# Projection order between the convolutions and the gates, and the SiLU delays, retimed in the Mamba chunk timetable

A Trainium2 kernel in raw Bass, reviewed for correctness before it was run.

## The reference

~~~python
import numpy as np
import jax
import jax.numpy as jnp
def _softmax(x, axis=-1):
    return jax.nn.softmax(x, axis=axis)
def _gelu(x):
    return jax.nn.gelu(x, approximate=True)
def _silu(x):
    return jax.nn.silu(x)
def _sigmoid(x):
    return jax.nn.sigmoid(x)
def _layernorm(x, axis=-1, eps=1e-05):
    m = jnp.mean(x, axis=axis, keepdims=True)
    v = jnp.var(x, axis=axis, keepdims=True)
    return (x - m) / jnp.sqrt(v + eps)
def _scatter_add(tgt, idx, src, axis=0):
    return tgt.at[idx].add(src)
def _segment_sum(src, seg, n):
    return jax.ops.segment_sum(src, seg, n)
kernel_name = 'mk_sandwich_d1_jaxref_r2_cdaef4'
def setup_inputs(seed: int=0):
    np.random.seed(seed)
    _w = jnp.asarray
    def _L0_attn_setup():
        import jax, jax.numpy as jnp
        import numpy as np
        N_LAYERS = 2
        D_MODEL = 512
        EXPAND = 2
        D_INNER = EXPAND * D_MODEL
        D_STATE = 16
        D_CONV = 4
        DT_RANK = (D_MODEL + 15) // 16
        BATCH = 2
        SEQ = 512
        def _mamba_block(x, W_in, w_c, b_c, W_x, W_dt, b_dt, A_log, Dp, W_out):
            xz = jnp.einsum('bld,ed->ble', x, W_in)
            xc, z = jnp.split(xz, 2, axis=-1)
            xc = xc.transpose(0, 2, 1)
            xc = jax.lax.conv_general_dilated(xc, w_c, window_strides=(1,), padding=[(D_CONV - 1, 0)], dimension_numbers=('NCH', 'OIH', 'NCH'), feature_group_count=D_INNER) + b_c[None, :, None]
            u = jax.nn.silu(xc).transpose(0, 2, 1)
            x_dbl = jnp.einsum('bld,ed->ble', u, W_x)
            dt, Bm, Cm = jnp.split(x_dbl, [DT_RANK, DT_RANK + D_STATE], axis=-1)
            delta = jax.nn.softplus(jnp.einsum('blr,dr->bld', dt, W_dt) + b_dt)
            A = -jnp.exp(A_log)
            dA = jnp.exp(jnp.einsum('bld,dn->bldn', delta, A))
            dBu = jnp.einsum('bld,bln,bld->bldn', delta, Bm, u)
            def step(h, inp):
                dA_t, dBu_t, C_t = inp
                h = dA_t * h + dBu_t
                return (h, jnp.einsum('bdn,bn->bd', h, C_t))
            h0 = jnp.zeros((x.shape[0], D_INNER, D_STATE), x.dtype)
            _, ys = jax.lax.scan(step, h0, (dA.transpose(1, 0, 2, 3), dBu.transpose(1, 0, 2, 3), Cm.transpose(1, 0, 2)))
            y = ys.transpose(1, 0, 2) + u * Dp
            y = y * jax.nn.silu(z)
            return jnp.einsum('bld,od->blo', y, W_out)
        def _forward(x, in_proj_w, conv_w, conv_b, x_proj_w, dt_proj_w, dt_proj_b, A_log, D, out_proj_w):
            residual = x
            for i in range(N_LAYERS):
                x = _mamba_block(x, in_proj_w[i], conv_w[i], conv_b[i], x_proj_w[i], dt_proj_w[i], dt_proj_b[i], A_log[i], D[i], out_proj_w[i])
            return x + residual
        key = jax.random.key(seed)
        ks = jax.random.split(key, 8)
        x = jax.random.normal(ks[0], (BATCH, SEQ, D_MODEL), jnp.float32)
        in_proj_w = jax.random.normal(ks[1], (N_LAYERS, 2 * D_INNER, D_MODEL), jnp.float32) * 0.02
        conv_w = jax.random.normal(ks[2], (N_LAYERS, D_INNER, 1, D_CONV), jnp.float32) * 0.2
        conv_b = jnp.zeros((N_LAYERS, D_INNER), jnp.float32)
        x_proj_w = jax.random.normal(ks[3], (N_LAYERS, DT_RANK + 2 * D_STATE, D_INNER), jnp.float32) * 0.02
        dt_proj_w = jax.random.normal(ks[4], (N_LAYERS, D_INNER, DT_RANK), jnp.float32) * 0.1
        dt_proj_b = jnp.full((N_LAYERS, D_INNER), float(np.log(np.expm1(0.01))), jnp.float32)
        A_log = jnp.tile(jnp.log(jnp.arange(1, D_STATE + 1, dtype=jnp.float32))[None, None, :], (N_LAYERS, D_INNER, 1))
        D = jnp.ones((N_LAYERS, D_INNER), jnp.float32)
        out_proj_w = jax.random.normal(ks[5], (N_LAYERS, D_MODEL, D_INNER), jnp.float32) * 0.02
        return {'x': x, 'in_proj_w': in_proj_w, 'conv_w': conv_w, 'conv_b': conv_b, 'x_proj_w': x_proj_w, 'dt_proj_w': dt_proj_w, 'dt_proj_b': dt_proj_b, 'A_log': A_log, 'D': D, 'out_proj_w': out_proj_w}
    _L0_attn_in = _L0_attn_setup()
    def _L0_ffn_setup():
        import jax, jax.numpy as jnp
        import numpy as np
        LN_EPS = 1e-05
        NORM_EPS = 1e-12
        def _layernorm(x, gamma, beta):
            mu = x.mean(axis=-1, keepdims=True)
            var = ((x - mu) ** 2).mean(axis=-1, keepdims=True)
            return (x - mu) * jax.lax.rsqrt(var + LN_EPS) * gamma + beta
        def _l2norm(x, axis):
            n = jnp.sqrt((x ** 2).sum(axis=axis, keepdims=True))
            return x / jnp.maximum(n, NORM_EPS)
        key = jax.random.key(seed)
        ks = jax.random.split(key, 4)
        B, N, D, E, S, H = (64, 128, 512, 16, 16, 128)
        x = jax.random.normal(ks[0], (B, N, D), dtype=jnp.float32)
        mu = jax.random.normal(ks[1], (D, E, S), dtype=jnp.float32) / np.sqrt(D)
        w1 = jax.random.normal(ks[2], (E, D, H), dtype=jnp.float32) * np.sqrt(2.0 / D)
        w2 = jax.random.normal(ks[3], (E, H, D), dtype=jnp.float32) * np.sqrt(2.0 / (H + D))
        return {'x': x, 'ln_gamma': jnp.ones((D,), jnp.float32), 'ln_beta': jnp.zeros((D,), jnp.float32), 'mu': mu, 'scale': jnp.ones((1,), jnp.float32), 'w1': w1, 'b1': jnp.zeros((E, H), jnp.float32), 'w2': w2, 'b2': jnp.zeros((E, D), jnp.float32)}
    _L0_ffn_in = _L0_ffn_setup()
    _d = {'L0_attn_x': _L0_attn_in['x'], 'L0_attn_in_proj_w': _L0_attn_in['in_proj_w'], 'L0_attn_conv_w': _L0_attn_in['conv_w'], 'L0_attn_conv_b': _L0_attn_in['conv_b'], 'L0_attn_x_proj_w': _L0_attn_in['x_proj_w'], 'L0_attn_dt_proj_w': _L0_attn_in['dt_proj_w'], 'L0_attn_dt_proj_b': _L0_attn_in['dt_proj_b'], 'L0_attn_A_log': _L0_attn_in['A_log'], 'L0_attn_D': _L0_attn_in['D'], 'L0_attn_out_proj_w': _L0_attn_in['out_proj_w'], 'L0_ffn_ln_gamma': _L0_ffn_in['ln_gamma'], 'L0_ffn_ln_beta': _L0_ffn_in['ln_beta'], 'L0_ffn_mu': _L0_ffn_in['mu'], 'L0_ffn_scale': _L0_ffn_in['scale'], 'L0_ffn_w1': _L0_ffn_in['w1'], 'L0_ffn_b1': _L0_ffn_in['b1'], 'L0_ffn_w2': _L0_ffn_in['w2'], 'L0_ffn_b2': _L0_ffn_in['b2']}
    _x0 = _d['L0_attn_x']
    _d['L0_attn_x'] = jax.random.normal(jax.random.fold_in(jax.random.key(seed), 1), (1, 8192, 512), dtype=_x0.dtype)
    del _x0
    return _d
def reference(L0_attn_x, L0_attn_in_proj_w, L0_attn_conv_w, L0_attn_conv_b, L0_attn_x_proj_w, L0_attn_dt_proj_w, L0_attn_dt_proj_b, L0_attn_A_log, L0_attn_D, L0_attn_out_proj_w, L0_ffn_ln_gamma, L0_ffn_ln_beta, L0_ffn_mu, L0_ffn_scale, L0_ffn_w1, L0_ffn_b1, L0_ffn_w2, L0_ffn_b2):
    def _L0_attn_ref(x, in_proj_w, conv_w, conv_b, x_proj_w, dt_proj_w, dt_proj_b, A_log, D, out_proj_w):
        import jax, jax.numpy as jnp
        import numpy as np
        N_LAYERS = 2
        D_MODEL = 512
        EXPAND = 2
        D_INNER = EXPAND * D_MODEL
        D_STATE = 16
        D_CONV = 4
        DT_RANK = (D_MODEL + 15) // 16
        BATCH = 2
        SEQ = 512
        def _mamba_block(x, W_in, w_c, b_c, W_x, W_dt, b_dt, A_log, Dp, W_out):
            xz = jnp.einsum('bld,ed->ble', x, W_in)
            xc, z = jnp.split(xz, 2, axis=-1)
            xc = xc.transpose(0, 2, 1)
            xc = jax.lax.conv_general_dilated(xc, w_c, window_strides=(1,), padding=[(D_CONV - 1, 0)], dimension_numbers=('NCH', 'OIH', 'NCH'), feature_group_count=D_INNER) + b_c[None, :, None]
            u = jax.nn.silu(xc).transpose(0, 2, 1)
            x_dbl = jnp.einsum('bld,ed->ble', u, W_x)
            dt, Bm, Cm = jnp.split(x_dbl, [DT_RANK, DT_RANK + D_STATE], axis=-1)
            delta = jax.nn.softplus(jnp.einsum('blr,dr->bld', dt, W_dt) + b_dt)
            A = -jnp.exp(A_log)
            dA = jnp.exp(jnp.einsum('bld,dn->bldn', delta, A))
            dBu = jnp.einsum('bld,bln,bld->bldn', delta, Bm, u)
            def step(h, inp):
                dA_t, dBu_t, C_t = inp
                h = dA_t * h + dBu_t
                return (h, jnp.einsum('bdn,bn->bd', h, C_t))
            h0 = jnp.zeros((x.shape[0], D_INNER, D_STATE), x.dtype)
            _, ys = jax.lax.scan(step, h0, (dA.transpose(1, 0, 2, 3), dBu.transpose(1, 0, 2, 3), Cm.transpose(1, 0, 2)))
            y = ys.transpose(1, 0, 2) + u * Dp
            y = y * jax.nn.silu(z)
            return jnp.einsum('bld,od->blo', y, W_out)
        def _forward(x, in_proj_w, conv_w, conv_b, x_proj_w, dt_proj_w, dt_proj_b, A_log, D, out_proj_w):
            residual = x
            for i in range(N_LAYERS):
                x = _mamba_block(x, in_proj_w[i], conv_w[i], conv_b[i], x_proj_w[i], dt_proj_w[i], dt_proj_b[i], A_log[i], D[i], out_proj_w[i])
            return x + residual
        return _forward(x, in_proj_w, conv_w, conv_b, x_proj_w, dt_proj_w, dt_proj_b, A_log, D, out_proj_w)
    def _L0_ffn_ref(x, ln_gamma, ln_beta, mu, scale, w1, b1, w2, b2):
        import jax, jax.numpy as jnp
        import numpy as np
        LN_EPS = 1e-05
        NORM_EPS = 1e-12
        def _layernorm(x, gamma, beta):
            mu = x.mean(axis=-1, keepdims=True)
            var = ((x - mu) ** 2).mean(axis=-1, keepdims=True)
            return (x - mu) * jax.lax.rsqrt(var + LN_EPS) * gamma + beta
        def _l2norm(x, axis):
            n = jnp.sqrt((x ** 2).sum(axis=axis, keepdims=True))
            return x / jnp.maximum(n, NORM_EPS)
        B, N, D = x.shape
        _, E, S = mu.shape
        xn = _layernorm(x, ln_gamma, ln_beta)
        x_unit = _l2norm(xn, axis=-1)
        mu_unit = _l2norm(mu, axis=0)
        logits = jnp.einsum('bnd,des->bnes', x_unit * scale, mu_unit)
        dispatch = jax.nn.softmax(logits, axis=1)
        combine = jax.nn.softmax(logits.reshape(B, N, E * S), axis=-1).reshape(B, N, E, S)
        slot_in = jnp.einsum('bnd,bnes->besd', xn, dispatch)
        h = jax.nn.gelu(jnp.einsum('besd,edh->besh', slot_in, w1) + b1[None, :, None, :], approximate=False)
        slot_out = jnp.einsum('besh,ehd->besd', h, w2) + b2[None, :, None, :]
        out = jnp.einsum('besd,bnes->bnd', slot_out, combine)
        return out
    x = L0_attn_x
    x = x + _layernorm(_L0_attn_ref(_layernorm(x, axis=-1), L0_attn_in_proj_w, L0_attn_conv_w, L0_attn_conv_b, L0_attn_x_proj_w, L0_attn_dt_proj_w, L0_attn_dt_proj_b, L0_attn_A_log, L0_attn_D, L0_attn_out_proj_w), axis=-1)
    x = x + _layernorm(_L0_ffn_ref(_layernorm(x, axis=-1), L0_ffn_ln_gamma, L0_ffn_ln_beta, L0_ffn_mu, L0_ffn_scale, L0_ffn_w1, L0_ffn_b1, L0_ffn_w2, L0_ffn_b2), axis=-1)
    return x
_drawn_inputs = setup_inputs
def setup_inputs(seed=0):
    import zlib
    import numpy as np
    out = dict(_drawn_inputs(seed))
    spreads = {'L0_attn_conv_b': (0.0, 0.1),
     'L0_attn_dt_proj_b': (-4.600165843963623, 0.2),
     'L0_attn_D': (1.0, 0.2),
     'L0_ffn_ln_gamma': (1.0, 0.2),
     'L0_ffn_ln_beta': (0.0, 0.1),
     'L0_ffn_b1': (0.0, 0.1),
     'L0_ffn_b2': (0.0, 0.1)}
    factors = {}
    for name, (base, spread) in spreads.items():
        noise = np.random.default_rng([zlib.crc32(name.encode()), seed]).standard_normal(out[name].shape)
        drawn = base * np.exp(spread * noise) if base else spread * noise
        out[name] = jnp.asarray(drawn.astype(out[name].dtype))
    for name, factor in factors.items():
        out[name] = (out[name] * factor).astype(out[name].dtype)
    return out
~~~

## The kernel before

This version passed the check below.

Parts that the change does not touch are left out, as marked.

~~~python
from contextlib import ExitStack
import concourse.bass as bass
from concourse import mybir
ALU = mybir.AluOpType
ACT = mybir.ActivationFunctionType
AX_X = mybir.AxisListType.X
F32 = mybir.dt.float32
P = 128
D_MODEL = 512
D_INNER = 1024
STATES = 16
TAPS = 4
RANK = 32
SEQ = 8192
LAYERS = 2
T = 512
J = T // P
NC = SEQ // T
KD = D_MODEL // P
NB = D_INNER // P
HB = NB // 2
GROUPS = 2 * STATES
SCANS = GROUPS * HB
XD = RANK + 2 * STATES
PAR = STATES + TAPS + 3
LN_EPS = 1e-5
NORM_EPS = 1e-12
EXPERTS = 16
SLOTS = 256
HID = 128
RING = 2
ORDER = [('conv_half', 0, 0), ('conv_half', 1, 0), ('delta', 4, 0), ('conv', 0, 8), ('conv_half', 2, 0), ('delta',
         5, 0), ('conv', 1, 0), ('conv_half', 3, 0), ('delta', 6, 0), ('conv', 2, 0), ('delta', 7, 0), ('conv_half',
         4, 0), ('conv', 3, 0), ('conv_half', 5, 0), ('conv', 4, 0), ('conv_half', 6, 0), ('conv', 5, 0),
         ('conv_half', 7, 0), ('conv', 6, 0), ('conv', 7, 0), ('norm', 0, 0), ('out', 0, 0), ('norm', 1, 8), ('norm', 2, 0),
         ('x_proj', 0, 0), ('norm', 3, 0), ('turn_c', 0, 0), ('out', 1, 0), ('delta_next', 0, 0),
         ('delta_next', 1, 0), ('out', 2, 0), ('delta_next', 2, 0), ('delta_next', 3, 4), ('out', 3, 0), ('gate', 0,
         4), ('gate', 1, 0), ('gate', 2, 0), ('gate', 3, 0), ('gate', 4, 0), ('gate', 5, 0), ('gate', 6, 0),
         ('gate', 7, 0)]
PRODUCTS = {"delta": 1, "conv_half": KD, "conv": TAPS, "out": NB, "x_proj": NB, "delta_next": 1, "turn_c": 1, "gate": KD, "norm": 1}
SLOTS_BODY = GROUPS * HB
PAIRS = SLOTS_BODY // 2
TAKE_LAG, TAPS_LEAD, XDBL_LAG, CONV_LAG, PROD_LAG = 3, 2, 3, 3, 2
TAKE_LATER = {('out', 0): -1, ('gate', 0): 1, ('gate', 2): 2, ('delta_next', 0): -1, ('conv', 5): -1, ('delta', 5): -1}
SILU_LATER = (4, 4, 1, 1)
V_SUM_AT = (10, 10, 10, 10, 10, 10, 10, 9, 9, 9, 10, 10, 10, 10, 10, 9)
JOIN_AT = (41, 72)
W_AT = {13: ('sum', 2), 16: ('product', 2), 20: ('sum', 3), 23: ('product', 3), 47: ('sum_next', 0), 51:
        ('product_next', 0), 55: ('sum_next', 1), 59: ('product_next', 1)}
HEAD_AT = {24: ('exponent', 1), 28: ('state', 1), 56: ('exponent_next', 0), 61: ('state_next', 0)}
HEAD_EXP_AT = {51: ('exp', 1), 117: ('exp_next', 0)}
BFIRST_AT = 24
NORM_SLOTS = (10, 11, 13, 14, 20, 22, 25, 27, 28, 30, 31, 51, 52, 53, 56)
NORM_STEPS = [("sum", j) for j in range(J)] + [("mean", 0)] + [("square", j) for j in range(J)] + [("log", 0), ("rstd", 0)] + [
              ("scale", j) for j in range(J)]
NORM_AT = dict(zip(NORM_SLOTS, NORM_STEPS))
BIAS_AT = 22
NORM_AHEAD = 2
NOT_FIRST = ("out",)
NOT_LAST = ("conv_half", "conv", "x_proj", "delta_next", "turn_c")
Y_AT = ((116, 118, 122, 124), (20, 28, 36, 44))
DIAG_AT = {106: (0, 0), 110: (0, 1), 119: (0, 2), 121: (0, 3), 12: (1, 0), 17: (1, 1), 26: (1, 2), 34: (1, 3)}
U_LOAD_AT = {25: [(0, 0)], 26: [(0, 1)], 30: [(0, 2)], 31: [(0, 3)], 3: [(1, 0)], 4: [(1, 1)], 7: [(1, 2)], 9: [(1, 3)]}
U_STORE_AT = {12: 0, 18: 1}
TURNS = 2
SUM_LAG = 1
H_RING = 3
B_RING = 2
DEC_RING = 4
BU_RING = 3
def turn_tiles():
    order, carried = [[] for _ in range(SLOTS_BODY)], []
    for s in range(SLOTS_BODY):
        k, j = divmod(s - SUM_LAG, J)
        order[s].append(("state", (k - 1) % GROUPS, j))
        if k < 1:
            carried.append(order[s][-1])
        for hf in range(2):
            if s in Y_AT[hf]:
                order[s].append(("y", hf, Y_AT[hf].index(s)))
                if hf == 1:
                    carried.append(order[s][-1])
    return order, carried
TURN_AT, CARRIED = turn_tiles()
WEIGHT = {"x_proj": 1.1, "delta": 1.25, "delta_next": 1.25, "turn_c": 0.5, "norm": 0.5, "state": 0.55, "y": 1.6}
def timetable():
    room = [-sum(WEIGHT[tile[0]] for tile in tiles_at) for tiles_at in TURN_AT]
    whole = sum(PRODUCTS[kind] * WEIGHT.get(kind, 1.0) for kind, _, _ in ORDER) - sum(room)
    room = [r + whole / (SLOTS_BODY - 3) for r in room]
    slot, left, end_of = 0, room[0], {}
    work, take = [[] for _ in range(SLOTS_BODY)], [[] for _ in range(2 * SLOTS_BODY)]
    for i, (kind, x, earliest) in enumerate(ORDER):
        if kind == "conv":
            earliest = max(earliest, end_of["conv_half", x] + CONV_LAG + TAKE_LATER.get(("conv_half", x), 0))
        if kind == "x_proj":
            earliest = end_of["conv", NB - 1] + TAKE_LATER.get(("conv", NB - 1), 0) + TAKE_LAG + SILU_LATER[1] + 4
        if kind in ("turn_c", "delta_next"):
            earliest = end_of["x_proj", 0] + XDBL_LAG + TAKE_LATER.get(("x_proj", 0), 0)
        slots = []
        for q in range(PRODUCTS[kind]):
            while left < WEIGHT.get(kind, 1.0) / 2 or slot < earliest:
                slot += 1
                left = min(left, 1.0) + room[slot]
            slots.append(slot)
            left -= WEIGHT.get(kind, 1.0)
        for at in sorted(set(slots)):
            lo = slots.index(at)
            work[at].append((kind, x, i, lo, lo + slots.count(at)))
        end = end_of[kind, x] = slots[-1]
        late = end + TAKE_LAG + TAKE_LATER.get((kind, x), 0)
        if kind == "conv_half":
            take[late - TAPS_LEAD].append(("taps", x, i))
        take[late].append((kind, x, i))
        if kind.startswith("delta") and x % 2 == 1:
            for q, part in enumerate(("exp", "ln")):
                take[late + 1 + q].append((part + kind[5:], x // 2, i))
        if kind == "conv" and x % HB == HB - 1:
            take[late + SILU_LATER[x // HB]].append(("silu_u", x // HB, i))
        if kind == "gate" and x % HB == HB - 1:
            take[late + SILU_LATER[2 + x // HB]].append(("silu_z", x // HB, i))
    return work, take, end_of
WORK, TAKE, END_OF = timetable()
def tiles(first, last, norms):
    kept = [i for i, (kind, _, _) in enumerate(ORDER)
            if not (first and kind in NOT_FIRST or last and kind in NOT_LAST or kind == "norm" and not norms)]
    return {i: n for n, i in enumerate(kept)}, len(kept)
PROJ_PROLOGUE = NB + 1 + 1 + HB + NORM_AHEAD * KD
V_AT = (0, 3)
HALF_Q = STATES // 2
V_BUFFER = (0, 1, 2, 1, 2, 1, 2, 1, 2, 1, 0, 1, 0, 1, 0, 1)
def by_act(tile):
    return tile[0] == "state" and tile[2] == V_AT[tile[1] % 2]
def emptied_before(q):
    old = max(o for o in range(-len(V_BUFFER), q) if V_BUFFER[o] == V_BUFFER[q])
    pair = old % len(V_BUFFER)
    return ("join", pair // HALF_Q) if pair % HALF_Q == 0 else ("pair", pair), old < 0
V_TAKE = [[] for _ in range(SLOTS_BODY)]
for slot, tiles_at in enumerate(TURN_AT):
    V_TAKE[min(slot + PROD_LAG, SLOTS_BODY - 1)].extend(tile for tile in tiles_at if by_act(tile))
HALF_C = STATES // 2
C_AT = (108, 10)
class Turns:
    def __init__(self, order):
        self.order = order
        self.index = {t: i for i, t in enumerate(self.order)}
        self.by_dve, self.by_act, dve, act = {}, {}, 0, 0
        for t in self.order:
            self.by_dve[t], self.by_act[t] = dve, act
            if by_act(t):
                act += 1
            else:
                dve += 1
        self.n_dve, self.n_act = dve, act
        self.before, self.at_end = {}, [None] * TURNS
        for t in self.order:
            self.before[t], self.at_end[BANK[t]] = self.at_end[BANK[t]], t
def sums():
    at, carried = [[] for _ in range(PAIRS)], []
    for q in range(GROUPS // 2):
        mine = [(4 * q + V_SUM_AT[q], ("pair", q))] if q % HALF_Q else []
        if q % HALF_Q == HALF_Q - 1:
            mine.append((JOIN_AT[q // HALF_Q], ("join", q // HALF_Q)))
        for p, op in mine:
            at[p % PAIRS].append(op)
            if p >= PAIRS:
                carried.append(op)
    return at, carried
SUM_AT, SUMS_CARRIED = sums()
SUMS = [op for at in SUM_AT for op in at]
SUMS_FIRST = [op for op in SUMS if op not in SUMS_CARRIED]
EVERY = [tile for slot in TURN_AT for tile in slot]
BANK = {tile: i % TURNS for i, tile in enumerate(EVERY)}
ALL_TURNS, FIRST_TURNS, END_TURNS = Turns(EVERY), Turns([tile for tile in EVERY if tile not in CARRIED]), Turns(CARRIED)
TURN_TILES, TURN_FIRST = len(ALL_TURNS.order), len(FIRST_TURNS.order)
C_SCAN, C_HS, C_BU, C_XC, C_Z, C_Y, C_W, C_PROJ, C_TURN, C_PROD, C_DEC = 8, H_RING, PAIRS, NB, 2, NB, NB, 8, 8, 8, SLOTS_BODY
class Kind:
    def __init__(self, layer, at_start=False, at_end=False, over=False, norms=False):
        self.layer = layer
        self.first, self.last = at_start and layer == 0, at_end and layer == LAYERS - 1
        self.enters, self.leaves = at_start and layer > 0, at_end and layer < LAYERS - 1
        self.layer_before = layer - self.enters
        self.layer_next = layer + self.leaves
        self.norms = norms
        self.place, self.n_tiles = tiles(self.first, self.last, norms)
        self.turns = FIRST_TURNS if self.first else END_TURNS if over else ALL_TURNS
        self.sums = SUMS_FIRST if self.first else SUMS_CARRIED if over else SUMS
    def has(self, what):
        return not (self.first and what in NOT_FIRST or self.last and what in NOT_LAST or what == "norm" and not self.norms)
def all_chunks(eng, run):
    for layer in range(LAYERS):
        start, end = layer * NC, layer * NC + NC - 1
        run(start, Kind(layer, at_start=True, norms=layer == 0))
        for G in range(start + 1, end):
            run(G, Kind(layer, norms=G + NORM_AHEAD < NC))
        run(end, Kind(layer, at_end=True))
PROJ_BASE = [PROJ_PROLOGUE]
all_chunks(None, lambda G, kind: PROJ_BASE.append(PROJ_BASE[G] + kind.n_tiles))
def proj_base(G, kind):
    return PROJ_BASE[G]
def turn_base(G, kind):
    return 0 if kind.first else G * TURN_TILES + (TURN_FIRST - TURN_TILES)
def dve_base(G, kind):
    return 0 if kind.first else G * ALL_TURNS.n_dve + (FIRST_TURNS.n_dve - ALL_TURNS.n_dve)
def act_base(G, kind):
    return 0 if kind.first else G * ALL_TURNS.n_act + (FIRST_TURNS.n_act - ALL_TURNS.n_act)
def sum_base(G, kind):
    return 0 if kind.first else G * len(SUMS) + (len(SUMS_FIRST) - len(SUMS))
def mamba_stack(nc, ctx, d, rstd, nmr):
    def sb(name, shape):
        return ctx.enter_context(nc.sbuf_tensor(name, shape, F32))
    def ps(name, shape):
        return ctx.enter_context(nc.psum_tensor(name, shape, F32))
    def sem(name):
        return ctx.enter_context(nc.semaphore(name))
    w_in = sb("w_in", [P, KD, 2 * D_INNER])
    w_out = sb("w_out", [P, NB, D_MODEL])
    w_x = sb("w_x", [P, NB, XD])
    w_dt = sb("w_dt", [XD + 1, D_INNER])
    par = sb("par", [P, PAR, NB])
    neg_a = sb("neg_a", [P, STATES, NB])
    conv_diag = sb("conv_diag", [P, 2, TAPS, P])
    d_diag = sb("d_diag", [P, 2, P])
    u_back = sb("u_back", [P, 2, T])
    ident = sb("ident_m", [P, P])
    zeros = sb("zeros_m", [P, NB * 3])
    x_conv = sb("x_conv", [P, KD, T])
    x_gate = sb("x_gate", [P, KD, T])
    conv_in = sb("conv_in", [P, 2, 3 + T])
    halo = sb("halo", [P, NB, 3])
    u = sb("u", [P, NB, T])
    delta = sb("delta", [P, NB, T])
    w = sb("w", [P, NB, T])
    zy = sb("zy", [P, NB, T])
    xdbl = sb("xdbl", [P, T])
    c_next = sb("c_next", [P, J, STATES])
    c_now = sb("c_now", [P, J, STATES])
    b_rep = sb("b_rep", [P, B_RING, T])
    bu = sb("bu", [P, BU_RING, 2, T])
    h = sb("h", [P, H_RING, HB, T])
    h_last = sb("h_last", [P, GROUPS * HB])
    h_first = sb("h_first", [P, 2, STATES, HB])
    a_first = sb("a_first", [P, STATES, HB])
    b_first = sb("b_first", [P, STATES])
    prod = sb("prod", [P, 3, 2, HB * P])
    acc = sb("acc", [P, 2, J, HB * P])
# ... lines 246 to 307 left out
    G_END = LAYERS * NC
# ... lines 309 to 323 left out
    PROLOGUE_NORMED = C_PROJ + KD + NB + KD
    LAST_NORM = ORDER.index(("norm", KD - 1, 0))
    @block.sync
    def _(sp):
# ... lines 328 to 375 left out
        def load_u(G, kind, hf, b):
            X = G - hf
# ... lines 378 to 383 left out
        def body(G, kind, before_last=False):
            new = kind.layer + 1
            next_but_one = kind.layer_next if not before_last else new
            for k in range(GROUPS):
                load_b(G, k)
                if k == BFIRST_AT and not kind.last:
                    load_first(G + 1)
                if k in U_STORE_AT and kind.has("conv"):
                    store_u(G + 1, U_STORE_AT[k])
                for hf, b in U_LOAD_AT.get(k, []):
# ... lines 394 to 448 left out
    def _(pe):
        pe.wait_ge(ident_set, 2)
        def parts(out, operands, part, count):
# ... lines 452 to 454 left out
            if part[1] == count:
                mm.then_inc(proj_full, 1)
        def conv_half(out, X, layer, b, part):
            if b == 0 and part[0] == 0:
                pe.wait_ge(conv_weights_in, layer * 32 + 32)
# ... lines 460 to 463 left out
            parts(out, lambda k: (w_in[:, k, b * P:(b + 1) * P], x_conv[:, k, :]), part, KD)
        def conv(out, X, b, part):
            if part[0] == 0:
                pe.wait_ge(convin_set, X * NB + (b + 1 + C_XC))
            parts(out, lambda k: (conv_diag[:, b % 2, k, :], conv_in[:, b % 2, k:k + T]), part, TAPS)
        def x_proj(out, X, layer, part):
            if part[0] == 0:
                pe.wait_ge(xproj_weights_in, layer * 16 + 16)
# ... lines 472 to 478 left out
        def out_proj(out, ydone, layer, o, part):
# ... lines 480 to 484 left out
            else:
                parts(out, lambda b: (zy[:, b, o * P:(o + 1) * P], w_out[:, b, :]), part, NB)
        def turn_c(out, X):
            pe.wait_ge(xdbl_set, X + 1)
            for j in range(J):
# ... lines 490 to 546 left out
        for b in range(NB):
            conv_half(prologue_bank(n), X, 0, b, (0, KD))
            n += 1
        for k in range(KD):
            turn_rows(prologue_bank(n), 1, k)
            n += 1
        x_proj(prologue_bank(n), X, 0, (0, NB))
        n += 1
        turn_c(prologue_bank(n), X)
        n += 1
        for b in range(HB):
            delta_proj(prologue_bank(n), X, 0, b)
            n += 1
        def body(G, kind):
            for s in range(SLOTS_BODY):
# ... lines 562 to 564 left out
                for what, x, i, lo, hi in WORK[s]:
# ... lines 566 to 568 left out
                    if what == "delta":
                        delta_proj(out, G, kind.layer, x)
                    if what == "delta_next":
                        delta_proj(out, G + 1, kind.layer_next, x)
                    if what == "conv_half":
                        conv_half(out, G + 1, kind.layer_next, x, (lo, hi))
                    if what == "conv":
                        conv(out, G + 1, x, (lo, hi))
                    if what == "out":
                        ydone = dve_base(G, kind) + (kind.turns.by_dve["y", 1, HB - 1] + 1 + C_TURN)
                        out_proj(out, ydone, kind.layer_before, x, (lo, hi))
                    if what == "norm":
                        turn_rows(out, G + NORM_AHEAD, x)
                    if what == "x_proj":
                        x_proj(out, G + 1, kind.layer_next, (lo, hi))
                    if what == "turn_c":
                        turn_c(out, G + 1)
                    if what == "gate":
                        gate(out, G, kind.layer, x, (lo, hi))
# ... lines 588 to 596 left out
    def _(act):
# ... lines 598 to 619 left out
        def set_d(G, kind, hf, b):
            X = G - hf
# ... lines 622 to 628 left out
        def taps(layer, b):
            if b == 0:
                act.wait_ge(conv_weights_in, layer * 32 + 32)
            for k in range(TAPS):
                act.activation(conv_diag[:, b % 2, k, :], ident[:], ACT.Copy, scale=par[:, STATES + k, b:b + 1])
        def conv_half(src, freed, X, b):
            act.wait_ge(proj_done, freed)
            if b < 2 and X > 0:
# ... lines 637 to 640 left out
            act.copy(halo[:, b, :], src[:, T - 3:T]).then_inc(proj_done, 1)
        def conv(src, X, b):
            act.wait_ge(w_set, X * NB + (b + 1))
            act.wait_ge(u_stored, ((X - 1) * 2 + b // HB + 1) * 16)
            act.activation(u[:, b, :], src, ACT.Identity, bias=par[:, conv_bias, b:b + 1]).then_inc(proj_done, 1)
        def silu_u(freed, hf):
            act.wait_ge(proj_done, freed)
            act.activation(u[:, hf * HB:hf * HB + HB, :], u[:, hf * HB:hf * HB + HB, :], ACT.Silu).then_inc(u_set, 1)
            exp_tables()
        def x_proj(src, X):
            act.wait_ge(b_stored, X * 16 + 16)
            if X > 0:
# ... lines 653 to 659 left out
            act.copy(spare[:], src[:, 0:1]).then_inc(proj_done, 1)
        def turn_c(src, X):
            act.copy(c_next[:], src.rearrange("p (j r) -> p j r", j=J)[:, :, RANK + STATES:XD]).then_inc(proj_done, 1)
        def delta_parts(src, X, b):
# ... lines 664 to 679 left out
        def out_proj(src, freed, G, o):
# ... lines 681 to 683 left out
            act.dma_start(d["xt"][bass.ds(G + NC, 1), :, o, :].rearrange("a p t -> (a p) t"), stage[:]).then_inc(out_stored, 16)
        def norm(X, what, j):
            step = X * 11
            if what == "sum":
# ... lines 688 to 764 left out
        for slot in NORM_AT:
            norm(0, *NORM_AT[slot])
        for k in range(KD):
            store_turned(first_tile(n), 0, k, n + 1 + C_PROJ)
            n += 1
        late = list(NORM_AT.values())
        for b in range(NB):
            if b > 1:
                act.wait_ge(first_conv, b - 1)
            conv_half(first_tile(n), n + C_PROJ, X, b)
            n += 1
            for what, j in late[b * 2:b * 2 + 2]:
                norm(1, what, j)
        act.wait_ge(first_conv, NB)
        for k in range(KD):
            store_turned(first_tile(n), 1, k, n + 1 + C_PROJ)
            n += 1
        for hf in range(2):
            act.wait_ge(first_conv, hf * HB + HB)
            silu_u(n + C_PROJ, hf)
        x_proj(first_tile(n), X)
        n += 1
        turn_c(first_tile(n), X)
        n += 1
        act.wait_ge(proj_done, n + C_PROJ)
# ... lines 790 to 798 left out
        def take_tiles(G, position, kind, now, behind):
            for what, x, i in TAKE[position]:
                if what.startswith("taps"):
                    if kind.has("conv_half"):
                        taps(kind.layer_next, x)
                    continue
                if not kind.has({"silu_u": "conv", "silu_z": "gate", "exp": "delta", "ln": "delta",
                                 "exp_next": "delta_next", "ln_next": "delta_next"}.get(what, what)):
                    continue
                place = kind.place[i] - (kind.n_tiles if behind else 0)
# ... lines 809 to 817 left out
                if what == "ln":
                    softplus_ln(G, x)
                if what == "conv_half":
                    conv_half(src, freed, G + 1, x)
                if what == "conv":
                    conv(src, G + 1, x)
                if what == "silu_u":
                    silu_u(freed + 1, x)
                if what == "out":
                    out_proj(src, freed + 1, G - 1, x)
                if what == "norm":
                    store_turned(src, G + NORM_AHEAD, x, freed + 1)
                if what == "x_proj":
                    x_proj(src, G + 1)
                if what == "turn_c":
                    turn_c(src, G + 1)
                if what == "delta_next":
                    delta_parts(src, G + 1, x)
                if what == "exp_next":
# ... lines 837 to 843 left out
        def body(G, kind):
            if kind.enters:
                set_a(G, kind.layer)
            if kind.leaves:
                last_half = ORDER.index(("conv_half", NB - 1, 0))
                clear_halo(kind.layer + 1, proj_base(G - 1, Kind(kind.layer)) + (last_half + 1 + C_PROJ))
            for k in range(GROUPS):
                for b in range(HB):
# ... lines 852 to 856 left out
                    if s in HEAD_EXP_AT:
                        what, hf = HEAD_EXP_AT[s]
                        X = G + what.endswith("_next")
# ... lines 860 to 874 left out
                    if s == C_AT[0] and not kind.last:
                        last = "state", STATES + HALF_C - 1, 2
                        act.wait_ge(x_done, dve_base(G, kind) + (kind.turns.by_dve[last] + 1 + C_TURN))
                        act.wait_ge(v_done, act_base(G, kind) + (kind.turns.by_act["state", last[1], 3] + 1 + C_PROD))
                        act.wait_ge(proj_done, proj_base(G, kind) + (kind.place[ORDER.index(("turn_c", 0, 0))] + 1 + C_PROJ))
                        take_c(0)
                    if kind.norms and s in NORM_AT:
                        norm(G + NORM_AHEAD, *NORM_AT[s])
                    if not kind.first:
                        take_tiles(G - 1, SLOTS_BODY + s, Kind(kind.layer_before), (G, kind), True)
# ... lines 885 to 899 left out
    def _(pool):
# ... lines 901 to 986 left out
        def delta_w(G, what, pair):
            X = G + what.endswith("_next")
# ... lines 989 to 992 left out
        def body(G, kind):
            for p in range(PAIRS):
# ... lines 995 to 999 left out
                if p in HEAD_AT:
                    what, hf = HEAD_AT[p]
                    X = G + what.endswith("_next")
# ... lines 1003 to 1101 left out
LOWEST = -3.4e38
# ... lines 1103 to 1109 left out
def makers(nc, ctx, tag):
    def sb(name, shape):
        return ctx.enter_context(nc.sbuf_tensor(name + tag, shape, F32))
    def ps(name, shape):
        return ctx.enter_context(nc.psum_tensor(name + tag, shape, F32))
    def sem(name):
        return ctx.enter_context(nc.semaphore(name + tag))
# ... lines 1117 to 1133 left out
TINY = NORM_EPS * NORM_EPS
# ... lines 1135 to 1601 left out
def moe_combine(nc, ctx, d, ident, e, slot_out, den_sq, shift, x1, x1_in):
# ... lines 1603 to 1616 left out
    H = J // 2
# ... lines 1618 to 1731 left out
def build(nc, x, in_w, par, x_w, dt_w, out_w, mu, gamma_t, beta_t, scale, w1, b1, w2, b2, out):
# ... lines 1733 to 1735 left out
    for name, shape in (("xt", [(LAYERS + 1) * NC, P, KD, T]), ("b_rows", [LAYERS * NC, STATES, T]), ("b_row_first", [LAYERS * NC, STATES]), ("u_rows", [LAYERS * NC, P, NB, T]),
                        ("x1", [NC, P, J, D_MODEL]), ("xh", [NC, P, J, D_MODEL])):
        d[name] = nc.dram_tensor(name, shape, F32, kind="Internal").ap()
    with ExitStack() as whole:
        rstd = whole.enter_context(nc.sbuf_tensor("rstd_x", [P, NC * J], F32))
        nmr = whole.enter_context(nc.sbuf_tensor("nmr_x", [P, NC * J], F32))
        with ExitStack() as ctx:
            mamba_stack(nc, ctx, d, rstd, nmr)
        def kept(name, shape):
            return whole.enter_context(nc.sbuf_tensor(name, shape, F32))
# ... lines 1746 to 1754 left out
        x1_in = [whole.enter_context(nc.semaphore(f"x1_in{n}")) for n in range(4)]
# ... lines 1756 to 1759 left out
def kernel(**inputs):
# ... lines 1761 to 1788 left out
    for name, v in arrays.items():
        v = _np.ascontiguousarray(v)
        ins[f"in_{name}_dram"] = v
        args.append(nc.dram_tensor(f"in_{name}_dram", v.shape, _mybir.dt.from_np(v.dtype), kind="ExternalInput").ap())
    args.append(nc.dram_tensor("out_0_dram", (SEQ, D_MODEL), F32, kind="ExternalOutput").ap())
# ... lines 1794 to 1797 left out
~~~

## The change

The change fills the gap in which TensorE waits for the second SiLU half before it can start `x_proj`. It moves `out 1` in front of `x_proj`, and moves `norm 2` behind it, where it and `norm 3` cover the wait for `xdbl`. `SILU_LATER` gives the `silu_u` passes more slack after their last convolution tile, and the first `silu_z` pass more after its last gate tile. Slots, take positions and tile numbers are all regenerated by `timetable()` and `tiles()`.

~~~diff
--- before.py
+++ after.py
@@ -31,19 +31,19 @@
 RING = 2
 ORDER = [('conv_half', 0, 0), ('conv_half', 1, 0), ('delta', 4, 0), ('conv', 0, 8), ('conv_half', 2, 0), ('delta',
          5, 0), ('conv', 1, 0), ('conv_half', 3, 0), ('delta', 6, 0), ('conv', 2, 0), ('delta', 7, 0), ('conv_half',
          4, 0), ('conv', 3, 0), ('conv_half', 5, 0), ('conv', 4, 0), ('conv_half', 6, 0), ('conv', 5, 0),
-         ('conv_half', 7, 0), ('conv', 6, 0), ('conv', 7, 0), ('norm', 0, 0), ('out', 0, 0), ('norm', 1, 8), ('norm', 2, 0),
-         ('x_proj', 0, 0), ('norm', 3, 0), ('turn_c', 0, 0), ('out', 1, 0), ('delta_next', 0, 0),
+         ('conv_half', 7, 0), ('conv', 6, 0), ('conv', 7, 0), ('norm', 0, 0), ('out', 0, 0), ('norm', 1, 8),
+         ('out', 1, 0), ('x_proj', 0, 0), ('norm', 2, 0), ('norm', 3, 0), ('turn_c', 0, 0), ('delta_next', 0, 0),
          ('delta_next', 1, 0), ('out', 2, 0), ('delta_next', 2, 0), ('delta_next', 3, 4), ('out', 3, 0), ('gate', 0,
          4), ('gate', 1, 0), ('gate', 2, 0), ('gate', 3, 0), ('gate', 4, 0), ('gate', 5, 0), ('gate', 6, 0),
          ('gate', 7, 0)]
 PRODUCTS = {"delta": 1, "conv_half": KD, "conv": TAPS, "out": NB, "x_proj": NB, "delta_next": 1, "turn_c": 1, "gate": KD, "norm": 1}
 SLOTS_BODY = GROUPS * HB
 PAIRS = SLOTS_BODY // 2
 TAKE_LAG, TAPS_LEAD, XDBL_LAG, CONV_LAG, PROD_LAG = 3, 2, 3, 3, 2
 TAKE_LATER = {('out', 0): -1, ('gate', 0): 1, ('gate', 2): 2, ('delta_next', 0): -1, ('conv', 5): -1, ('delta', 5): -1}
-SILU_LATER = (4, 4, 1, 1)
+SILU_LATER = (6, 6, 2, 1)
 V_SUM_AT = (10, 10, 10, 10, 10, 10, 10, 9, 9, 9, 10, 10, 10, 10, 10, 9)
 JOIN_AT = (41, 72)
 W_AT = {13: ('sum', 2), 16: ('product', 2), 20: ('sum', 3), 23: ('product', 3), 47: ('sum_next', 0), 51:
         ('product_next', 0), 55: ('sum_next', 1), 59: ('product_next', 1)}
~~~

## The check

The check is the build for the chip, then a run in the instruction-level simulator with its race detector on. The run must end, and the outputs must be finite and agree with the reference within bounds. The ways it can end:

A. it passes
B. a data race: two accesses to the same memory (SBUF, PSUM or DRAM) that nothing orders, a PSUM bank conflict among them
C. a semaphore race: a wait that different increments can meet, or an increment or clear that is not ordered with a wait and can change what the wait sees
D. deadlock or hang: instructions wait on each other for ever, whether the build finds the cycle, the simulator stops, or the run times out
E. NaN or inf turns up in an output or on the way
F. wrong values: finite, but they differ from the reference by more than the check allows
G. a read of memory that was never written or still holds another tile's data, or an access out of bounds
H. the build refuses the kernel: no space, an operand or instruction that the hardware rules do not allow, or a check of the builder such as low-precision accumulation
I. the chip stops the program with an error

## The review, before the run

**Method.** The dataflow is unchanged, so the generated schedule is what needs checking. `whole` is 149.3 + 83.2 = 232.5, which gives 1.86 per slot. A plain slot has room 1.31 and a y slot has −0.29. Up to `norm 1` at slot 64 the result is the same as before: `conv 7` ends at 57 and `out 0` at 63.

**New slots.**
- `out 1` runs over 64–70.
- `x_proj` may start from 57+3+6+4 = 70 and runs over 71–77.
- `norm 2` is at 77. `norm 3` is at 77 or 78, because the remaining room is nominally exactly 0.25, the threshold.
- `turn_c` may start from 77+3 = 80 and sits at 80, leaving 1.81.
- `delta_next 0` has the same earliest slot and needs only 0.625, so it also sits at 80. `delta_next 1` follows at 81.
- `out 2` ends at 87, `out 3` at 95 and `gate 7` at 123. Everything fits in 128 slots.

**Take order on ScalarE (least trusted place).** `late = end + TAKE_LAG + TAKE_LATER.get((kind, x), 0)` gives:
- `out 1` 73, `x_proj` 80, `norm 2` 80, `norm 3` 80 or 81.
- `turn_c`: 80+3 = **83**.
- `delta_next 0`: 80+3−1 = **82**, because of the retained `('delta_next', 0): -1`.

ScalarE therefore takes `delta_next 0` before `turn_c`, although `turn_c` precedes it in `ORDER`. Before the change these positions were 84 and 79, so takes followed tile order.

This matters because `proj_done` is a plain count. Each take adds one (`act.copy(c_next[:], ...).then_inc(proj_done, 1)`), and a count of n is read as "the first n tiles are free". `RING = 2`, `TURNS = 2` and `DEC_RING = 4` add up to the eight PSUM banks, so the projection ring appears to have two.

Let `turn_c` be tile i. `delta_next 0` is i+1, and `delta_next 1` is i+2, which shares the bank of `turn_c`. TensorE should wait until i+1 tiles are free. The take of `delta_next 0` at position 82 supplies that increment while `turn_c` is still unread.

TensorE, at slot 81, is then free to write `delta_next 1` over the bank. ScalarE reads the same bank at position 83 through `turn_c(src, X)`. No semaphore orders that write against that read.

It happens in the first body, since `turn_c` and `delta_next` are missing only from the last chunk. The Trainium skill's PSUM page says that unsynchronised access by two engines to one bank and quadrant is a collision error. If the write lands first, `c_next` receives delta projections instead of C.

**Other takes.** From `conv_half 0` at 5 to `norm 1` at 67, order holds. After `turn_c` come `delta_next 1` 84, `out 2` 90, `delta_next 2` 91, `delta_next 3` 92 and `out 3` 98. The gates are 102, 104, 109, 110, 113, 116, 120 and 126. These are in order.

**Hang suspicion.** `norm 3` needs the bank of `x_proj`, freed at ScalarE position 80, while TensorE stands at slot 77 or 78. The state tile of slot 77 belongs to ScalarE and is taken at position 79. If `norm 3` falls in slot 77 and the hidden TensorE loop issues turn tiles after `WORK`, the two would block each other. With turn tiles first, or `norm 3` at 78, they do not. The scan and decay rings need only PE turns up to about slot 72.

**Checked and safe.**
- `silu_u` falls at 42 and 66, before the `u` stores at slots 48 and 72 (`U_STORE_AT`).
- `silu_z` falls at 112 and 127. Half 0 is still ahead of the y tiles at 116, and half 1 no longer spills into the next body.
- `zy`: `out 3` still precedes `gate 0` on TensorE, so a full gate tile implies that the reads of `zy` are done.
- `take_c` at slot 108 waits for the place of `turn_c`, and by then the count covers both swapped tiles.
- `ORDER.index(("norm", KD - 1, 0))` still resolves.
- Per-kind tile counts and `PROJ_BASE` are unchanged, because `ORDER` is only permuted.
- Arithmetic, shapes and allocations are untouched.

The stage buffers of `out_proj` and `store_turned` are not shown, so their reuse in the new order stays unverified.

Chances: A 4%, B 76%, C 2%, D 9%, E 1%, F 6%, G 1%, H 1%, I 0%.

Forecast: B.

## The result

The version failed with a data race.

~~~text
PsumBankConflict: PSUM bank conflict (core 0): PE WRITE(proj) and the earlier Activation READ(proj) both use PSUM bank 7, partitions 0-31, and nothing orders them: the earlier instruction is Activation instruction #366 and engine PE is only synchronized with Activation instructions through #365. Two engines may not access one 2048-byte PSUM bank within the same 32-partition quadrant at the same time, reads included and whether or not their bytes overlap (here partitions 0-127 on Activation and 0-127 on PE): the bank is one single-ported RAM per partition and the hardware does not arbitrate. On trn2 the NEFF runs to completion and NRT reports TRAINIUM_NC_ERROR_TYPE_PSUM_COLLISION (NRT_EXEC_COMPLETED_WITH_ERR, code 1004), a colliding read can return corrupted data and a colliding Activation or DVE write is mostly dropped; measured for every pairing of a PE write, an Activation read or write and a DVE read or write in one block, clean across quadrants and across banks. Order the two with a semaphore wait, or put them on different banks. (neuron-cc's scheduler fences such pairs, in a pass concourse does not run; Tile serializes the accesses to each PSUM bank.)
Prior Instruction I-35274 : ACT TensorCopy wait:S[proj_full]>=48 out=[dt.float32@c_next_set:[[64, 128], [1, 64]]] in=[dt.float32@proj_set+560:[[1024, 128], [128, 4], [1, 16]]]  update:S[proj_done]++1
Current Instruction I-4098 :  PE Matmult wait:S[xdbl_set]>=2 out=[dt.float32@proj_set+512:[[1024, 128], [1, 512]]] in=[dt.float32@xdbl_set:[[512, 65], [1, 512]], dt.float32@w_dt_set+128:[[1024, 65], [1, 128]]] start_tensor_calc=True stop_tensor_calc=True tile_size=(128, 128) tile_position=(0, 0)  update:S[proj_full]++1
~~~

## The repair

A later version passed the same check. Against the failing version:

~~~diff
--- before.py
+++ after.py
@@ -35,25 +35,25 @@
          ('conv_half', 7, 0), ('conv', 6, 0), ('conv', 7, 0), ('norm', 0, 0), ('out', 0, 0), ('norm', 1, 8),
          ('out', 1, 0), ('x_proj', 0, 0), ('norm', 2, 0), ('norm', 3, 0), ('turn_c', 0, 0), ('delta_next', 0, 0),
          ('delta_next', 1, 0), ('out', 2, 0), ('delta_next', 2, 0), ('delta_next', 3, 4), ('out', 3, 0), ('gate', 0,
          4), ('gate', 1, 0), ('gate', 2, 0), ('gate', 3, 0), ('gate', 4, 0), ('gate', 5, 0), ('gate', 6, 0),
          ('gate', 7, 0)]
 PRODUCTS = {"delta": 1, "conv_half": KD, "conv": TAPS, "out": NB, "x_proj": NB, "delta_next": 1, "turn_c": 1, "gate": KD, "norm": 1}
 SLOTS_BODY = GROUPS * HB
 PAIRS = SLOTS_BODY // 2
 TAKE_LAG, TAPS_LEAD, XDBL_LAG, CONV_LAG, PROD_LAG = 3, 2, 3, 3, 2
-TAKE_LATER = {('out', 0): -1, ('gate', 0): 1, ('gate', 2): 2, ('delta_next', 0): -1, ('conv', 5): -1, ('delta', 5): -1}
-SILU_LATER = (6, 6, 2, 1)
+TAKE_LATER = {('out', 0): -1, ('gate', 0): 1, ('gate', 2): 2, ('turn_c', 0): -1, ('conv', 5): -1, ('delta', 5): -1}
+SILU_LATER = (6, 6, 4, 4)
 V_SUM_AT = (10, 10, 10, 10, 10, 10, 10, 9, 9, 9, 10, 10, 10, 10, 10, 9)
 JOIN_AT = (41, 72)
-W_AT = {13: ('sum', 2), 16: ('product', 2), 20: ('sum', 3), 23: ('product', 3), 47: ('sum_next', 0), 51:
-        ('product_next', 0), 55: ('sum_next', 1), 59: ('product_next', 1)}
-HEAD_AT = {24: ('exponent', 1), 28: ('state', 1), 56: ('exponent_next', 0), 61: ('state_next', 0)}
+W_AT = {13: ('sum', 2), 16: ('product', 2), 20: ('sum', 3), 23: ('product', 3), 46: ('sum_next', 0), 49:
+        ('product_next', 0), 52: ('sum_next', 1), 56: ('product_next', 1)}
+HEAD_AT = {24: ('exponent', 1), 28: ('state', 1), 54: ('exponent_next', 0), 60: ('state_next', 0)}
 HEAD_EXP_AT = {51: ('exp', 1), 117: ('exp_next', 0)}
 BFIRST_AT = 24
 NORM_SLOTS = (10, 11, 13, 14, 20, 22, 25, 27, 28, 30, 31, 51, 52, 53, 56)
 NORM_STEPS = [("sum", j) for j in range(J)] + [("mean", 0)] + [("square", j) for j in range(J)] + [("log", 0), ("rstd", 0)] + [
               ("scale", j) for j in range(J)]
 NORM_AT = dict(zip(NORM_SLOTS, NORM_STEPS))
 BIAS_AT = 22
 NORM_AHEAD = 2
 NOT_FIRST = ("out",)
~~~

## Why

**The fault.** The new `ORDER` places `('turn_c', 0, 0), ('delta_next', 0, 0), ('delta_next', 1, 0)` in a row. The entry `('delta_next', 0): -1` in `TAKE_LATER` stayed as it was. The previous order had all eight products of `out 1` between `turn_c` and `delta_next 0`, so the −1 could not reverse anything: the takes were at 79 and 84.

In the failing version both kinds have the same earliest slot, `end_of["x_proj", 0] + XDBL_LAG`. `x_proj` ends at slot 77, so that slot is 80. The room there is 1.0 + 1.31 = 2.31. After `turn_c` (0.5) 1.81 remains, and after `delta_next 0` (1.25) 0.56 remains. The last value is below 0.625, so `delta_next 1` goes to slot 81.

`late = end + TAKE_LAG + TAKE_LATER.get((kind, x), 0)` then gives 83 for `turn_c` and 82 for `delta_next 0`. ScalarE takes the later tile first.

**Matching the message.** The prologue makes 22 tiles. In the first body `out` is dropped, so `turn_c` has place 25 and is projection tile 47 counted from 0. `delta_next 0` is tile 48 and `delta_next 1` is tile 49. The copy into `c_next` waits for `proj_full` ≥ 48, which agrees.

`proj` has a partition step of 1024 words, two banks of 512. Tiles 47 and 49 are odd and share the second bank. The read address 560 is 512 + `RANK` + `STATES`. The matmul reads `w_dt_set+128`, which is b = 1, and waits for `xdbl_set` ≥ 2, which is X = 1. It is `delta_next 1` issued from body 0.

`proj_done` is a plain count. The writer of tile 49 needs 48 tiles freed, tile 47 included. With the takes swapped, the take of tile 48 supplies that increment before the read of tile 47. PE is therefore ordered only through Activation #365, and the read is #366. The `xdbl_set` wait concerns the input of the matmul, not the bank.

**The repair.** The `TAKE_LATER` line cures the fault. It drops the −1 of `delta_next 0` and gives it to `turn_c`, so the takes become 82 and 83. The 48th release is then `turn_c`'s own, made by the copy that reads the bank. This is real ordering, not a silenced check.

By the same arithmetic, dropping the old entry alone would put both at 83, with `turn_c` appended first. Adding the new entry alone would put both at 82 in that order. Either half should be enough against this race (not run).

The other lines have nothing to do with the race. `SILU_LATER` changes only its last two values, which place `silu_z`; `x_proj` and `silu_u` use the first two. `HEAD_AT` moves work in the pair loop, and `W_AT`, whose use is left out, seems to do the same; `timetable()`, which sets the order of the projection takes, reads neither.

**Not settled.** The PE wait on `proj_done` and the increment in `delta_parts` are among the lines left out. They are inferred from `freed`, from the visible increments and from the message. Which instruction #365 is, is not shown. In the run the read is the earlier access, so no wrong value is shown.

## On a chip

It can do harm on a chip. The Trainium skill's PSUM page says that a TensorE write meeting a ScalarE read in one bank and quadrant is not arbitrated, ends with status 1004 and can return wrong data. By the code, a write that came first would also put delta projections into `c_next`; how the two engines would be timed on a chip is not shown.

## The review in hindsight

The review named the fault and chose the right letter. The deciding step was to compute take positions as well as slots: "ScalarE therefore takes `delta_next 0` before `turn_c`, although `turn_c` precedes it in `ORDER`." It then read `proj_done` as a prefix count and looked for the next tile in the same bank, which gave `delta_next 1` over `turn_c` in the first body, the pair that the tool reports.

One suspicion stayed open: that `norm 3` could block on the bank of `x_proj`. The repaired version keeps the same `ORDER`, the same `SILU_LATER[1]` and so the same slot for `norm 3`, and it passes, so that was no hang. The same run also closes the question of the stage buffers in the new order.

The review's case "If the write lands first" was not what the run showed; the tool lists the read as the earlier access. That does not weaken the finding, since nothing orders the two.

## What to carry to other kernels

Where one counting semaphore frees the slots of a ring, a count of n means "the first n tiles" for every n only if the consumer releases tiles in the order in which they were produced. When a schedule is reordered, recompute the consumer's positions for neighbouring tiles, per-item offsets left over from the old order included, and check that they still follow production order, ties included. Then find the tile that reuses the bank of any tile released late: for PSUM, an unordered write and read of one bank and quadrant by two engines can collide.
